# A change to a kernel

A Trainium2 kernel in raw Bass. Each change is traced through the code before it is run; then its result is given, and at the end why.

## The inputs

From the reference program:

~~~python
kernel_name = 'mk_gnn_preln_d1_gnn_r32_c5feb2'
_drawn_inputs = setup_inputs
def setup_inputs(seed: int=0):
    np.random.seed(seed)
    _w = jnp.asarray
    def _rec_inputs():
        import jax
        import jax.numpy as jnp
        _gk = jax.random.key(seed)
        x = -0.000202 + 1 * jax.random.normal(jax.random.fold_in(_gk, 1), (3125, 128), jnp.float32)
        src = jax.random.randint(jax.random.fold_in(_gk, 2), (50000,), 0, 3125, jnp.int32)
        dst = jax.random.randint(jax.random.fold_in(_gk, 3), (50000,), 0, 3125, jnp.int32)
        _o = jnp.argsort(dst, stable=True)
        src = src[_o]
        dst = dst[_o]
        edge_type_16 = jax.random.randint(jax.random.fold_in(_gk, 12), (50000,), 0, 16, jnp.int32)
        node_type_8 = jax.random.randint(jax.random.fold_in(_gk, 13), (3125,), 0, 8, jnp.int32)
        return (x, src, dst, edge_type_16, node_type_8)
    x, src, dst, edge_type_16, node_type_8 = _rec_inputs()
    def _L0_gnn_setup():
        import jax, jax.numpy as jnp
        import numpy as np
        N_NODES = 50000
        N_EDGES = 20000
        D = 128
        N_RELS = 16
        N_NTYPES = 8
        key = jax.random.key(seed)
        ks = jax.random.split(key, 9)
        return {'feats': jax.random.normal(ks[0], (N_NODES, D), dtype=jnp.float32), 'W_edge': jax.random.normal(ks[1], (N_RELS, D, D), dtype=jnp.float32) / np.sqrt(D), 'b_edge': jax.random.normal(ks[2], (N_RELS, D), dtype=jnp.float32) * 0.02, 'W_node': jax.random.normal(ks[3], (N_NTYPES, D, D), dtype=jnp.float32) / np.sqrt(D), 'b_node': jax.random.normal(ks[4], (N_NTYPES, D), dtype=jnp.float32) * 0.02, 'src': jax.random.randint(ks[5], (N_EDGES,), 0, N_NODES, dtype=jnp.int32), 'dst': jax.random.randint(ks[6], (N_EDGES,), 0, N_NODES, dtype=jnp.int32), 'ntypes': jax.random.randint(ks[7], (N_NODES,), 0, N_NTYPES, dtype=jnp.int32), 'etypes': jax.random.randint(ks[8], (N_EDGES,), 0, N_RELS, dtype=jnp.int32)}
    _L0_gnn_all = _L0_gnn_setup()
    _L0_gnn_in = {k: v for k, v in _L0_gnn_all.items() if k in ('W_edge', 'b_edge', 'W_node', 'b_node')}
    del _L0_gnn_all
    return {'x': x, 'src': src, 'dst': dst, 'edge_type_16': edge_type_16, 'node_type_8': node_type_8, 'L0_gnn_W_edge': _L0_gnn_in['W_edge'], 'L0_gnn_b_edge': _L0_gnn_in['b_edge'], 'L0_gnn_W_node': _L0_gnn_in['W_node'], 'L0_gnn_b_node': _L0_gnn_in['b_node']}
def setup_inputs(seed=0):
    import zlib
    import numpy as np
    out = dict(_drawn_inputs(seed))
    spreads = {}
    factors = {'L0_gnn_b_node': 7.548}
    for name, (base, spread) in spreads.items():
        noise = np.random.default_rng([zlib.crc32(name.encode()), seed]).standard_normal(out[name].shape)
        drawn = base * np.exp(spread * noise) if base else spread * noise
        out[name] = jnp.asarray(drawn.astype(out[name].dtype))
    for name, factor in factors.items():
        out[name] = (out[name] * factor).astype(out[name].dtype)
    return out
~~~

## The kernel

This version passes the check below. Parts that the changes do not touch are left out, as marked.

~~~python
import concourse.bass as bass
from concourse import mybir
from contextlib import ExitStack
F32, F16, I32, BF16 = mybir.dt.float32, mybir.dt.float16, mybir.dt.int32, mybir.dt.bfloat16
ALU = mybir.AluOpType
ACT = mybir.ActivationFunctionType
AX = mybir.AxisListType
def gnn_layer(nc, x, src, dst, etype, ntype, w_edge, b_edge, w_node, b_node, out):
    N, D = x.shape
    E = src.shape[0]
    R = w_edge.shape[0]
    K = w_node.shape[0]
    P = 128
    NB = (N + P - 1) // P
    SEG = 8
    NLAST = N - (NB - 1) * P
# ... lines 17 to 25 left out
    PPB = 8
    LATE = 3
    BODY = 4 * PPB
# ... lines 29 to 35 stand in the diff
    assert MID <= 2048
    FETCH_PARTS = ((0, 9), (9, 17), (17, NB))
    assert 2 * (LATE + ITERS * BODY) <= NTF
    PADTYPE = 64
    PER = BODY + 2
    QUADS = (NT + 3) // 4
    WQ = 44
    CB = 7
    CA = 5
    CITERS = QUADS // (2 * CB)
    assert CITERS * 2 * CB == QUADS and 2 * QUADS == PAIRS and CB * WQ <= 512
    CN = NB * P + WQ
    RCW = NB * R * P // P
    PIECES = 3
# ... lines 50 to 56 stand in the diff
    with ctx:
        def sb(name, shape, dt):
            return ctx.enter_context(nc.sbuf_tensor(name, shape, dt))
        def ps(name, shape, dt=F32):
            return ctx.enter_context(nc.psum_tensor(name, shape, dt))
        def sem(name):
            return ctx.enter_context(nc.semaphore(name))
        xs = sb("xs", [P, NB, D], F32)
        hh = sb("hh", [P, NB, 2 * D], F16)
        union_a = sb("union_a", [P, 2 * R * P], F32)
        hf = union_a[:, 0:NB * D].rearrange("p (b d) -> p b d", d=D)
        Sn = union_a[:, :].rearrange("p (q t n) -> p q t n", q=2, t=R)
        union_b = sb("union_b", [P, 2 * R * P], F32)
        MROWS = 3 * CH + 1
# ... lines 71 to 78 stand in the diff
        stats = sb("stats", [P, NB, 6], F32)
        mv = sb("mv", [P, NB, 2], F32)
        rstd = sb("rstd", [P, NB], F32)
# ... lines 82 to 106 left out
        kcol = sb("kcol", [P, 1], F32)
        wmask = sb("wmask", [P, NB, K], F32)
        w_all = sb("w_all", [P, R + K, D], F32)
        bias = sb("bias", [P, D], F32)
        bsel = sb("bsel", [P, NB * P], F32)
        S = sb("S", [P, R, RING + W], F32)
        G = sb("G", [P, 2 * (BODY + LATE), 2 * D], F16)
# ... lines 114 to 118 left out
        count_of = union_b[:, CN:CN + WQ * 2 * CB].bitcast(F16).rearrange("p (n c) -> p n c", n=WQ)
# ... lines 120 to 125 left out
        dg = sb("dg", [P, 2, K, P], F16)
        hN = sb("hN", [P, 2, K, P], F32)
        viol = hN[:, :, :, :].rearrange("p q k n -> p (q k n)")
        bs = sb("bs", [64, 2, P], F32)
        os_ = sb("os", [P, 2, D], F32)
        nt_row = G[:, :, :].rearrange("p s d -> p (s d)").bitcast(I32)[:, 0:NB * P]
        goh = G[:, 8:8 + R * P // (2 * D), :].rearrange("p s d -> p (s d)")
# ... lines 133 to 141 left out
        node_ps = ps("node_ps", [P, K, P])
        out_ps = ps("out_ps", [P, 512])
        node_flat = node_ps[:, :, :].rearrange("p k n -> p (k n)")
# ... lines 145 to 150 stand in the diff
        ntrow_in = sem("ntrow_in")
        consts = sem("consts")
        vstep = sem("vstep")
        var_ready = sem("var_ready")
        std_ready = sem("std_ready")
        rstd_ready = sem("rstd_ready")
        hi_done = sem("hi_done")
        et_out = sem("et_out")
# ... lines 159 to 167 stand in the diff
        h_ready = sem("h_ready")
        h_stored = sem("h_stored")
        src_ready = sem("src_ready")
# ... lines 171 to 174 left out
        zeroed_s = sem("zeroed_s")
        mask_ready = sem("mask_ready")
        cvec = sem("cvec")
        c_oh = sem("c_oh")
        c_mm = sem("c_mm")
        c_out = sem("c_out")
        c_out_v = sem("c_out_v")
# ... lines 182 to 186 left out
        pair_mm = sem("pair_mm")
        s_add = sem("s_add")
        rc_in = [sem("rc_in0"), sem("rc_in1")]
        scaled = sem("scaled")
# ... lines 191 to 193 left out
        zeroed = sem("zeroed")
        dg_ready = sem("dg_ready")
        node_mm = sem("node_mm")
        hn_ready = sem("hn_ready")
        out_mm = sem("out_mm")
        fin = sem("fin")
        os_free = sem("os_free")
        row_in = [sem("row_in0"), sem("row_in1")]
        row_used = sem("row_used")
        count_set = sem("count_set")
        fetch_oh = sem("fetch_oh")
        fetch_mm = sem("fetch_mm")
        fetched = sem("fetched")
# ... lines 207 to 211 left out
        g_mm = sem("g_mm")
        g_blk = sem("g_blk")
# ... lines 214 to 216 left out
        def sp_load_rc(sp, b, p):
            sp.wait_ge(scaled, b + 1)
# ... lines 219 to 223 left out
        def sp_load_row(sp, f, p):
            sp.wait_ge(row_used, f + 1)
# ... lines 226 to 229 left out
        def dve_fetch(dve, b, p, use, part):
            if part == 0:
                dve.wait_ge(row_in[p], (use + 1) * 16)
                nc.vector.tensor_scalar(src_r16[:, p, :], src_row[:, p, :], float(-MID), None,
                                        ALU.add).then_inc(row_used, 1)
                dve.wait_ge(fetch_mm, b + 1)
                dve.wait_ge(row_used, b + 3)
            first, end = FETCH_PARTS[part]
            nc.vector.tensor_tensor(fetch[:, first:end, :],
                                    src_r16[:, p:p + 1, :].to_broadcast([P, end - first, P]),
                                    node_of[:, first:end, :], ALU.is_equal).then_inc(fetch_oh, 1)
        def pe_fetch(pe, b, part):
            pe.wait_ge(fetch_oh, 3 * b + part + 1)
            if part == 0:
                pe.wait_ge(fetched, b + 1)
            for k in range(*FETCH_PARTS[part]):
                last = nc.tensor.matmul(misc[:, 0:2 * D], fetch[:, k, :], hh[:, k, :],
                                        start=(k == 0), stop=(k == NB - 1))
            if part == 2:
                last.then_inc(fetch_mm, 1)
        def act_fetch(act, b):
            act.wait_ge(fetch_mm, b + 2)
            nc.scalar.activation(G[:, 2 * slot_of(fetch_pair(b)) + 1, :], misc[:, 0:2 * D],
                                 ACT.Copy).then_inc(fetched, 1)
# ... lines 254 to 259 left out
        def sp_store(sp, b, p, use, rows=P):
            sp.wait_ge(fin, b + 3)
            sp.dma_start(out[bass.ds(b * P, rows), :], os_[0:rows, p, :]).then_inc(stored[p], 16)
            sp.wait_ge(stored[p], (use + 1) * 16)
            sp.sem_inc(os_free, 1)
        def act_node(act, b, p):
            act.wait_ge(node_mm, b + 1)
            for k in range(K):
                last = nc.scalar.activation(dg[:, p, k, :], id16[:, :], ACT.Copy,
                                            scale=wmask[:, bass.ds(b, 1), k])
            last.then_inc(dg_ready, 1)
# ... lines 271 to 279 stand in the diff
        def act_zero_quarters(act, b, r):
            act.wait_ge(quart, 4 * (b + 1))
            nc.scalar.activation(S[:, :, r * P:(r + 1) * P], zeros3, ACT.Copy).then_inc(zeroed, 1)
        def pe_node(pe, b, p):
            pe.wait_ge(dg_ready, b + 1)
            pe.wait_ge(hn_ready, b + 1)
            for half in range(2):
                kk = slice(half * K // 2, (half + 1) * K // 2)
                for part in range(2):
                    last = nc.tensor.matmul(node_ps[:, kk, :],
                                            hh[:, bass.ds(b, 1), part * D:(part + 1) * D].rearrange("p o d -> p (o d)"),
                                            dg[:, p, kk, :], start=(part == 0), stop=(part == 1))
            last.then_inc(node_mm, 1)
# ... lines 293 to 298 stand in the diff
                nc.tensor.matmul(into[0:rows, 0:D], hN[:, p, k, 0:rows], w_all[:, R + k, :],
                                 start=(k == 0), stop=False)
            nc.tensor.matmul(into[0:rows, 0:D], bs[0:40, p, 0:rows], bias[0:40, :], start=False, stop=False)
        def pe_out_edge(pe, b, p, half, into=None, rows=P):
            into = out_ps if into is None else into
            if half == 0:
                pe.wait_ge(scaled, b + 3)
            for t in range(half * R // 2, (half + 1) * R // 2):
                last = nc.tensor.matmul(into[0:rows, 0:D], Sn[:, p, t, 0:rows], w_all[:, t, :],
                                        start=False, stop=(t == R - 1))
            if half == 1:
                last.then_inc(out_mm, 1)
        def pe_out_quarters(pe, b, p, half, into=None, rows=P):
            into = out_ps if into is None else into
            pe.wait_ge(quart, 4 * b + 2 * half + 2)
            for t in range(half * R // 2, (half + 1) * R // 2):
                last = nc.tensor.matmul(into[0:rows, 0:D], Sn[:, p, t, 0:rows], w_all[:, t, :],
                                        start=False, stop=(t == R - 1))
# ... lines 317 to 323 stand in the diff
                b, v = k // PPB, k % PPB
                if b >= 1 and v in quarter_steps(b - 1):
                    users.append(("quarter", 4 * (b - 1) + quarter_steps(b - 1).index(v)))
                users.append(("pair", LATE + k))
# ... lines 328 to 332 left out
        place = {user: k for k, user in enumerate(users)}
        def bank_of(user):
            return acc[place[user] % 4]
        def added_upto(pair):
            if pair < LATE:
                return pair + 1
            i, u = (pair - LATE) // BODY, (pair - LATE) % BODY
            return LATE + i * PER + u + 1
        def wait_bank(pe, user):
            k = place[user] - 4
            if k >= 0:
                kind, n = users[k]
                if kind == "pair":
# ... lines 346 to 360 left out
        def dve_scale(dve, b, p, r, use, rows=P):
            dve.wait_ge(rc_in[p], (use + 1) * 16)
            dve.wait_ge(out_mm, b + 1)
            if rows == P:
                dve.wait_ge(zeroed, b + 1)
            nc.vector.tensor_tensor(Sn[:, p, :, 0:rows], S[:, :, r * P:r * P + rows], rcb[:, p, :, 0:rows],
                                    ALU.mult).then_inc(scaled, 1)
        def dve_quarter(dve, b, q, adds, rows=P):
            user = ("quarter", 4 * b + q)
            if q == 0:
                dve.wait_ge(out_mm, b + 1)
                if rows == P:
                    dve.wait_ge(zeroed, b + 1)
# ... lines 374 to 379 left out
        def dve_finish(dve, b, p, result=None, rows=P):
            result = out_ps if result is None else result
            dve.wait_ge(out_mm, b + 3)
            dve.wait_ge(os_free, b + 1)
            nc.vector.scalar_tensor_tensor(os_[0:rows, p, :], result[0:rows, 0:D], 0.0,
                                           xs[0:rows, bass.ds(b, 1), :].rearrange("p o d -> p (o d)"),
                                           ALU.max, ALU.add).then_inc(fin, 1)
# ... lines 387 to 403 left out
        def gather(pool, slot, index, done):
            nc.gpsimd.indirect_dma_start(
                out=G[:, slot, :], out_offset=None, in_=h_table[:, :],
                in_offset=bass.IndirectOffsetOnAxis(ap=index, axis=0)).then_inc(done, 16)
        block = ctx.enter_context(nc.Block())
        @block.sync
        def _(sp):
# ... lines 411 to 416 left out
            sp.dma_start(xs[0:NLAST, NB - 1, :], x[(NB - 1) * P:N, :]).then_inc(x_in[4], 16)
            for k, c in enumerate((4, 0, 1, 2, 3)):
                sp.wait_ge(h_ready, k + 1)
                sp.dma_start(h_table[5 * c * P:5 * (c + 1) * P, :].rearrange("(b p) d -> p b d", p=P),
                             hh[:, 5 * c:5 * (c + 1), :]).then_inc(h_stored, 16)
            sp.dma_start(w_all[:, 0:R, :], w_edge.rearrange("t d f -> d t f")).then_inc(w_in, 16)
            sp.dma_start(w_all[:, R:R + K, :], w_node.rearrange("t d f -> d t f")).then_inc(w_in, 16)
            sp.wait_ge(consts, 2)
            sp.dma_start(bias[0:R, :], b_edge[:, :]).then_inc(w_in, 16)
            sp.dma_start(bias[32:32 + K, :], b_node[:, :]).then_inc(w_in, 16)
            sp.wait_ge(flag_ready, 1)
            bad = sp.value_load(flag[0:1, 0:1], min_val=0, max_val=FLAG_MAX)
# ... lines 429 to 442 stand in the diff
                for b in range(NB - 1):
                    if 2 <= b + 1 < NB - 2:
# ... lines 445 to 451 left out
            with sp.Else():
                def one(b, p, use, rows=P):
                    sp.wait_ge(g_rc, b + 1)
                    sp.dma_start(rc_table[bass.ds(b, 1)].rearrange("o t n -> (o t) n"),
# ... lines 456 to 466 left out
        def _(pool):
# ... lines 468 to 483 left out
            nc.gpsimd.iota(kcol[32:64, :], pattern=[[0, 1]], base=0, channel_multiplier=1,
                           allow_small_or_imprecise_dtypes=True).then_inc(consts, 1)
            pool.wait_ge(consts, 6)
# ... lines 487 to 493 stand in the diff
                for a in range(2):
                    gather(pool, 2 * slot_of(j) + a, src_t[:, 2 * j + a:2 * j + a + 1],
# ... lines 496 to 498 left out
            with pool.If(bad < 1):
                for pair in range(LATE, PAIRS):
                    if pair >= SLOTS:
                        pool.wait_ge(pair_mm, BODY + pair - SLOTS + 1)
                        pool.sem_inc(issuing, 1)
                    for a in range(2):
                        if not is_fetched(pair, a):
# ... lines 506 to 519 stand in the diff
            nc.scalar.activation(vv[:, 1, :], vv[:, 1, :], ACT.Sqrt)
            row = 0
            for arr in (src, dst, etype):
                act.dma_start(meta_i[:, row:row + CH - 1, :],
                              arr[0:(CH - 1) * P * P].rearrange("(c p e) -> p c e", p=P, e=P)
                              ).then_inc(meta_in, 16)
                full = NTF - (CH - 1) * P
                act.dma_start(meta_i[0:full, row + CH - 1, :],
                              arr[(CH - 1) * P * P:NTF * P].rearrange("(p e) -> p e", e=P)
                              ).then_inc(meta_in, 16)
                act.dma_start(meta_i[full:full + 1, row + CH - 1, 0:ELAST],
                              arr[NTF * P:E].rearrange("(o e) -> o e", o=1)).then_inc(meta_in, 16)
                row += CH
            act.dma_start(meta_i[0:NB - 1, row, :],
                          ntype[0:(NB - 1) * P].rearrange("(p e) -> p e", e=P)).then_inc(meta_in, 16)
            act.dma_start(meta_i[NB - 1:NB, row, 0:NLAST],
                          ntype[(NB - 1) * P:N].rearrange("(o e) -> o e", o=1)).then_inc(meta_in, 16)
# ... lines 537 to 543 stand in the diff
                last.then_inc(relu_done, 1)
            def high(c):
                act.wait_ge(relu_done, c + 1)
                nc.scalar.activation(hh[:, 5 * c:5 * c + 5, 0:D], hf[:, 5 * c:5 * c + 5, :],
                                     ACT.Copy).then_inc(hi_done, 1)
# ... lines 549 to 558 stand in the diff
            relu(3)
            high(2)
            high(3)
            nc.scalar.activation(src_t[:, :], acc[0][:, 0:TC], ACT.Copy).then_inc(src_ready, 1)
            act.wait_ge(meta_tr, 4)
# ... lines 564 to 571 stand in the diff
            nc.scalar.activation(count_of, iota_w[:, 0:WQ].unsqueeze(2).to_broadcast([P, WQ, 4 * CB]),
                                 ACT.Copy).then_inc(count_set, 1)
            for buf in cnt_q:
                nc.scalar.activation(buf, zcol[0:R, :].to_broadcast([R, CN]), ACT.Copy).then_inc(cnt_zeroed, 1)
# ... lines 576 to 578 left out
            with act.If(bad < 1):
                act.wait_ge(seg_ready, 1)
                act.wait_ge(cnt_zeroed, 2)
                for i in range(CITERS):
                    for q in range(2):
                        batch = 2 * i + q
                        at = windows(quad_i, batch * CB, CA, mybir.EngineType.Activation)
                        act.wait_ge(c_mm, batch + 2)
                        for v in range(CA):
# ... lines 588 to 603 stand in the diff
                body(0, True)
# ... lines 605 to 612 stand in the diff
                        act.wait_ge(g_mm, n + 1)
                        nc.scalar.activation(src_s[:, 0:1], src_t[:, bass.ds(t, 1)],
                                             ACT.Copy).then_inc(g_src, 1)
                def one(b, p):
                    sweep(b)
# ... lines 618 to 623 stand in the diff
                    one(2 * i + 1, 1)
# ... lines 625 to 630 stand in the diff
                for c in range(CH):
                    last = nc.tensor.transpose(acc[a][:, c * P:(c + 1) * P], meta_f[:, a * CH + c, :], id32[:, :])
                last.then_inc(meta_tr, 1)
            nc.tensor.transpose(misc[:, 0:P], meta_f[:, 3 * CH, :], id32[:, :]).then_inc(meta_tr, 1)
# ... lines 635 to 637 left out
            pe.wait_ge(viol_ready, 1)
            pe.wait_ge(et_out, 3)
            nc.tensor.matmul(misc[0:1, 256:257], ones[:, 0:1], nviol[:, 1:2],
# ... lines 641 to 652 stand in the diff
                def count(batch):
                    q = batch % 2
                    pe.wait_ge(c_oh, batch + 1)
                    if batch >= 2:
                        pe.wait_ge(c_out, batch)
                        pe.wait_ge(c_out_v, batch)
# ... lines 659 to 664 left out
                    last.then_inc(c_mm, 1)
                def sums(pair, o):
# ... lines 667 to 673 left out
                    for a, w in ((1, W), (0, W0)):
                        for part in range(2):
                            last = nc.tensor.matmul(window[:, :, 0:w],
                                                    G[:, 2 * g_slot + a, part * D:(part + 1) * D],
                                                    oh[:, o, a, 0:R * w].rearrange("p (t n) -> p t n", n=w),
                                                    start=(a == 1 and part == 0), stop=(a == 0 and part == 1))
                    last.then_inc(pair_mm, 1)
                for j in range(LATE):
# ... lines 682 to 685 left out
                def body(i, first):
                    for u in range(BODY):
                        g, v = u // PPB, u % PPB
                        before = not (first and g == 0)
                        if v == PPB - 1 and before:
                            pe.wait_ge(fetched, 4 * i + g + 1)
# ... lines 692 to 694 left out
                        if first and LATE + u == CITERS:
                            pe.wait_ge(c_out, 2 * CITERS + 1)
                            pe.wait_ge(c_out_v, 2 * CITERS + 1)
# ... lines 698 to 725 left out
            with pe.Else():
                pe.wait_ge(w_in, 64)
                def tile(s, n, first, last_tile):
                    pe.wait_ge(g_rows[s // SEG], (n - s * NT + 1) * 16)
                    pe.wait_ge(g_oh, n + 1)
                    for q in range(4):
                        for part in range(2):
                            nc.tensor.matmul(acc[q][:, :], G[:, 0, part * D:(part + 1) * D],
                                             goh[:, q * 512:(q + 1) * 512],
                                             start=first and part == 0, stop=last_tile and part == 1)
                    nc.tensor.matmul(misc[0:R, 0:P], gt[:, :], gn[:, :],
                                     start=first, stop=last_tile).then_inc(g_mm, 1)
                def one(s, b, p):
                    pe.wait_ge(g_blk, b + 1)
# ... lines 740 to 751 left out
        def _(dve):
            steps = [0]
            def own(ins):
                ins.then_inc(vstep, 1)
                steps[0] += 1
            def settle():
                dve.wait_ge(vstep, steps[0])
            nc.vector.memset(xs[:, NB - 1, :], 0.0)
            nc.vector.memset(vv[:, 1, :], 1.0)
# ... lines 761 to 767 stand in the diff
                    own(nc.vector.bn_stats(stats[:, b, :], xs[:, b, :]))
                settle()
                for b in range(5 * c, 5 * c + 5):
                    own(nc.vector.bn_aggr(mv[:, b, :], stats[:, b, :]))
            def variance(part):
                settle()
                nc.vector.tensor_scalar(vv[:, 0, PARTS[part]], mv[:, PARTS[part], 1], 1e-5, None,
                                        ALU.add).then_inc(var_ready, 1)
            def inverse(part):
                bb = PARTS[part]
                var, r, t = (vv[:, k, bb] for k in range(3))
                dve.wait_ge(var_ready, part + 1)
                dve.wait_ge(std_ready, part + 1)
                own(nc.vector.reciprocal(r, t))
                settle()
                own(nc.vector.scalar_tensor_tensor(t, r, -0.5 * H_SCALE, r, ALU.mult, ALU.mult))
                settle()
                own(nc.vector.tensor_tensor(t, t, var, ALU.mult))
                settle()
                own(nc.vector.scalar_tensor_tensor(rstd[:, bb], t, 1.5 * H_SCALE, r, ALU.add, ALU.mult))
                settle()
                nc.vector.scalar_tensor_tensor(nmr[:, bb], mv[:, bb, 0], -1.0, rstd[:, bb],
                                               ALU.mult, ALU.mult).then_inc(rstd_ready, 1)
            def split(c):
# ... lines 792 to 814 stand in the diff
            settle()
            own(nc.vector.tensor_scalar(hh[:, 20:25, 0:D], hf[:, 20:25, :], 0.0, None, ALU.max))
            settle()
            nc.vector.scalar_tensor_tensor(hh[:, 20:25, D:2 * D], hf[:, 20:25, :], 0.0, hh[:, 20:25, 0:D],
# ... lines 819 to 824 left out
            own(nc.vector.tensor_tensor(rel[:, :].rearrange("p (j a) -> p j a", a=2),
                                        dst_t[:, :].rearrange("p (j a) -> p j a", a=2),
                                        base_b[:, :].unsqueeze(2).to_broadcast([P, TC // 2, 2]), ALU.subtract))
            own(nc.vector.tensor_tensor(relq[:, :].rearrange("p (j a) -> p j a", a=4),
# ... lines 829 to 836 left out
            own(nc.vector.tensor_tensor(viol[:, V2:V3], base_b[:, 0:PAIRS], pair16[:, :], ALU.subtract))
            own(nc.vector.tensor_copy(quad_f[:, :], base_b[:, 0:2 * QUADS:2]))
            settle()
            own(nc.vector.tensor_tensor(viol[:, V3:V4], quad_f[:, 2:QUADS], quad_f[:, 0:QUADS - 2],
                                        ALU.subtract))
            settle()
            def in_range(cols, values, low, high):
                own(nc.vector.tensor_scalar(viol[:, cols], values, -0.5 * (low + high), 2.0 / (high - low + 1),
                                            ALU.add, ALU.mult))
            in_range(slice(0, V1 // 2), rel[:, 0:V1:2], 0, W0 - 1)
            in_range(slice(V1 // 2, V1), rel[:, 1:V1:2], 0, W - 1)
            in_range(slice(V1, V2), relq[:, :], 0, WQ - 1)
            in_range(slice(V2, V3), viol[:, V2:V3], -16 * LATE, AHEAD)
            in_range(slice(V3, V4), viol[:, V3:V4], WQ, 2 * N)
            settle()
            own(nc.vector.tensor_reduce(nviol[:, 0:1], viol[:, 0:V4], AX.X, ALU.max, apply_absolute_value=True))
            settle()
# ... lines 854 to 856 left out
            own(nc.vector.tensor_copy(base_i[:, :], dst_t[0:1, 0:TC:2]))
            own(nc.vector.tensor_copy(quad_i[:, :], dst_t[0:1, 0:4 * QUADS:4]))
            settle()
            own(nc.vector.tensor_scalar(ring_i[:, :], base_i[:, :], RING - 1, None, ALU.bitwise_and))
            dve.wait_ge(et_out, 3)
            own(nc.vector.scalar_tensor_tensor(seg[:, 0:TC:2], et_t[:, 0:TC:2], float(W0), rel[:, 0:TC:2],
                                               ALU.mult, ALU.add))
            settle()
            nc.vector.scalar_tensor_tensor(seg[:, 1:TC:2], et_t[:, 1:TC:2], float(W), rel[:, 1:TC:2],
# ... lines 866 to 881 stand in the diff
                nc.vector.tensor_scalar(ind, count, 1.0, None, ALU.min).then_inc(cvec, 1)
                nc.vector.tensor_scalar(rc, count, 1.0, H_SCALE, ALU.max, ALU.mult).then_inc(cvec, 1)
                dve.wait_ge(cvec, steps_before + 2)
                nc.vector.reciprocal(rc, rc).then_inc(done, 1)
            with dve.If(bad < 1):
                DVE = mybir.EngineType.DVE
                def count_oh(batch, q):
                    c0 = batch * 4 * CB
                    for one_hots, column, n in ((tcnt, et16, R), (ncnt, relq, WQ)):
                        last = nc.vector.tensor_tensor(
                            one_hots[:, q, :, :],
                            column[:, bass.ds(c0, 4 * CB)].unsqueeze(1).to_broadcast([P, n, 4 * CB]),
                            count_of[:, 0:n, :], ALU.is_equal)
                    last.then_inc(c_oh, 1)
                def count_out(batch, at):
                    q = batch % 2
                    for v in range(CA, CB):
                        last = nc.vector.tensor_copy(cnt_q[(q + v) % 2][:, bass.ds(at[v - CA], WQ)],
                                                     count_v[q][:, v * WQ:(v + 1) * WQ])
                    last.then_inc(c_out_v, 1)
                def count_step(batch):
                    at = windows(quad_i, batch * CB + CA, CB - CA, DVE)
                    dve.wait_ge(c_mm, batch + 2)
                    if batch + 2 < 2 * CITERS:
# ... lines 906 to 911 left out
                def onehot(o, cols):
                    for a, width in ((0, R * W0), (1, R * W)):
                        last = nc.vector.tensor_scalar(oh[:, o, a, 0:width], iota_w[:, 0:width], cols[:, a:a + 1],
                                                       None, ALU.is_equal)
                    last.then_inc(oh_ready, 1)
                def add(pair, at, adds):
                    dve.wait_ge(pair_mm, BODY + pair + 1)
                    dve.wait_ge(s_add, adds)
                    span = S[:, :, bass.ds(at, W)]
                    nc.vector.tensor_tensor(span, span,
                                            bank_of(("pair", pair))[:, 0:R * W].rearrange("p (t n) -> p t n", n=W),
                                            ALU.add).then_inc(s_add, 1)
# ... lines 924 to 927 left out
                at = windows(ring_i, 0, LATE, DVE)
                for j in range(LATE):
                    ahead = j + LATE
                    count_step(2 * j)
                    count_step(2 * j + 1)
# ... lines 933 to 957 stand in the diff
                    done = 0
                    for u in range(BODY):
                        pair = LATE + i * BODY + u
                        g, v = u // PPB, u % PPB
                        if u % 4 == 0:
                            at = windows(ring_i, LATE + i * BODY + u, 4, DVE)
                        ahead = pair + 3
# ... lines 965 to 975 stand in the diff
                            dve_quarter(dve, b - 1, quarter_steps(b - 1).index(v), n0 + done)
                        onehot((u + 3) % 4, seg[:, 2 * ahead:2 * ahead + 2])
# ... lines 978 to 981 left out
                        add(pair, at[u % 4], n0 + done)
                        done += 1
                        if u == BODY - 1:
                            dve.wait_ge(zeroed, 4 * i + g + 1)
                            dve.wait_ge(s_add, n0 + done)
                            nc.vector.tensor_tensor(S[:, :, 0:W], S[:, :, 0:W], S[:, :, RING:RING + W],
                                                    ALU.add).then_inc(s_add, 1)
# ... lines 989 to 1001 left out
                for q in range(4):
                    dve_quarter(dve, NB - 2, q, LATE + ITERS * PER)
                add(PAIRS - 1, at[0], LATE + ITERS * PER)
                for q in range(4):
                    dve_quarter(dve, NB - 1, q, LATE + ITERS * PER + 1, NLAST)
                dve_finish(dve, NB - 2, 1)
                dve_finish(dve, NB - 1, 0, misc, NLAST)
            with dve.Else():
                nc.vector.memset(bbase[:, 0:1], 0.0).then_inc(g_vec, 1)
                GV = 6
                def tile(b, t):
                    n = b * NT + t
                    v0 = 1 + b + n * GV
                    def done(k):
                        dve.wait_ge(g_vec, v0 + k)
                    dve.wait_ge(g_mm, n + 1)
                    done(0)
                    d, v, lo, hi, col = (gcol[:, k:k + 1] for k in range(5))
                    nc.vector.tensor_tensor(v, dst_t[:, bass.ds(t, 1)], bbase[:, 0:1],
# ... lines 1021 to 1024 left out
                    nc.vector.scalar_tensor_tensor(col, et_t[:, bass.ds(t, 1)], float(P), v,
                                                   ALU.mult, ALU.add).then_inc(g_vec, 1)
                    done(4)
                    nc.vector.scalar_tensor_tensor(d, col, 1.0, lo, ALU.add, ALU.mult).then_inc(g_vec, 1)
# ... lines 1029 to 1031 left out
                    nc.vector.tensor_scalar(goh[:, :], iota1[:, :], d, None, ALU.is_equal)
                    nc.vector.tensor_scalar(gn[:, :], iota_w[:, 0:P], v, None, ALU.is_equal)
                    nc.vector.tensor_scalar(gt[:, :], iota_w[:, 0:R], et_t[:, bass.ds(t, 1)], None,
                                            ALU.is_equal).then_inc(g_oh, 1)
                def one(b, p, use):
                    with dve.Fori(0, NT) as t:
                        tile(b, t)
                    dve.wait_ge(g_mm, (b + 1) * NT + 1)
                    dve.wait_ge(zeroed, b + 1)
# ... lines 1041 to 1046 left out
                    nc.vector.tensor_scalar(bbase[:, 0:1], bbase[:, 0:1], float(P), None,
                                            ALU.add).then_inc(g_vec, 1)
                    dve.sem_inc(g_blk, 1)
# ... lines 1050 to 1073 left out
~~~

## The check

Each version is built for the chip and then run in the instruction-level simulator with its race detector on. The run must end, and the outputs must be finite and agree with the reference within bounds. A version can fail by a data race, a semaphore race, a deadlock, NaN or inf, wrong values, a read of memory that it has not written, or a refusal by the build. The simulator fills memory that was never written with NaN and refuses most reads of bytes that still belong to an earlier tile.

## Change 1, to the kernel above

~~~diff
--- before.py
+++ after.py
@@ -29,7 +29,7 @@
     ITERS = (PAIRS - LATE) // BODY
     assert PAIRS - LATE - ITERS * BODY == 1 and NB == 4 * ITERS + 1 and R * W <= 512
     AHEAD = 128
-    SLOTS = 12
+    SLOTS = 16
     TURN = 2 * SLOTS
     H_SCALE = 4096.0
     MID = NB * P // 2
@@ -50,7 +50,8 @@
     BLK = R * P
     QT = R // 4
     h_table = nc.dram_tensor("h_table", (NB * P, 2 * D), F16, kind="Internal").ap()
-    cnt_table = nc.dram_tensor("cnt_table", (NB, R, P), F32, kind="Internal").ap()
+    cnt_tables = [nc.dram_tensor(f"cnt_table{q}", (NB, R, P), F32, kind="Internal").ap() for q in range(2)]
+    ind_table = nc.dram_tensor("ind_table", (NB, R, P), F32, kind="Internal").ap()
     rc_table = nc.dram_tensor("rc_table", (NB, R, P), F32, kind="Internal").ap()
     piece_table = nc.dram_tensor("piece_table", (PIECES, NB * BLK), BF16, kind="Internal").ap()
     ctx = ExitStack()
@@ -71,8 +72,8 @@
         meta_i = union_b[:, 0:MROWS * P].bitcast(I32).rearrange("p (c e) -> p c e", e=P)
         meta_f = union_b[:, MROWS * P:2 * MROWS * P].rearrange("p (c e) -> p c e", e=P)
         cnt_q = [union_b[0:R, 0:CN], union_a[0:R, 0:CN]]
-        cnt = cnt_q[0]
         rc_w = union_a[:, CN:CN + RCW]
+        rc_w2 = union_a[:, CN + RCW:CN + 2 * RCW]
         rcb = union_b[:, :].rearrange("p (q t n) -> p q t n", q=2, t=R)
         pieces = union_b[0:PIECES, :].bitcast(BF16).rearrange("p (h c) -> p h c", h=2)
         rc_p = sb("rc_p", [P, PIECES, RCW], BF16)
@@ -145,6 +146,7 @@
         count_a = [misc[0:R, :], node_flat[0:R, 0:512]]
         count_v = [out_ps[0:R, :], node_flat[0:R, 512:1024]]
         xpad_set = sem("xpad_set")
+        row_padded = sem("row_padded")
         x_in = [sem(f"x_in{c}") for c in range(5)]
         meta_in = sem("meta_in")
         w_in = sem("w_in")
@@ -159,9 +161,13 @@
         relu_done = sem("relu_done")
         meta_cast = sem("meta_cast")
         cnt_zeroed = sem("cnt_zeroed")
-        cnt_ready = sem("cnt_ready")
         cnt_moved = sem("cnt_moved")
+        cnt_back = sem("cnt_back")
         ind_ready = sem("ind_ready")
+        ind_moved = sem("ind_moved")
+        ind_in = sem("ind_in")
+        hi_pool = sem("hi_pool")
+        bs_ready = sem("bs_ready")
         meta_tr = sem("meta_tr")
         dst_out = sem("dst_out")
         base_bc = sem("base_bc")
@@ -271,9 +277,10 @@
         def act_node_out(act, b, p):
             act.wait_ge(node_mm, b + 3)
             act.wait_ge(out_mm, b + 1)
-            nc.scalar.activation(bs[0:40, p, :], bsel[0:40, bass.ds(b * P, P)], ACT.Copy)
             nc.scalar.activation(hN[:, p, :, :], node_ps[:, :, :], ACT.Copy,
                                  scale=1.0 / H_SCALE).then_inc(hn_ready, 1)
+        def act_bias(act, b, p):
+            nc.scalar.activation(bs[0:40, p, :], bsel[0:40, bass.ds(b * P, P)], ACT.Copy).then_inc(bs_ready, 1)
         def act_zero(act, b, r):
             act.wait_ge(scaled, b + 3)
             nc.scalar.activation(S[:, :, r * P:(r + 1) * P], zeros3, ACT.Copy).then_inc(zeroed, 1)
@@ -293,6 +300,7 @@
         def pe_out_node(pe, b, p, into=None, rows=P):
             into = out_ps if into is None else into
             pe.wait_ge(hn_ready, b + 2)
+            pe.wait_ge(bs_ready, b + 1)
             if into is out_ps:
                 pe.wait_ge(fin, b + 2)
             for k in range(K):
@@ -317,7 +325,7 @@
             if half == 1:
                 last.then_inc(out_mm, 1)
         def quarter_steps(b):
-            return (2, 3, 4, 5) if b == 0 else (0, 1, 2, 3)
+            return (3, 4, 5, 6) if b == 0 else (0, 1, 2, 3)
         def bank_order():
             users = [("pair", j) for j in range(LATE)]
             for k in range(ITERS * BODY):
@@ -429,14 +437,22 @@
             with sp.If(bad < 1):
                 sp_load_row(sp, 0, 0)
                 sp_load_row(sp, 1, 1)
-                sp.wait_ge(cnt_ready, 1)
-                sp.dma_start(cnt_table.rearrange("b t n -> t b n"),
-                             cnt[:, 0:NB * P].rearrange("t (b n) -> t b n", n=P)).then_inc(cnt_moved, 16)
-                sp.wait_ge(cnt_moved, 16)
+                sp.wait_ge(c_out, 2 * CITERS + 1)
+                sp.wait_ge(c_out_v, 2 * CITERS + 1)
                 wide = "b t n -> (b t n)"
-                sp.dma_start(rc_w, cnt_table.rearrange(wide).rearrange("(p c) -> p c", p=P)).then_inc(cnt_moved, 16)
+                for q in range(2):
+                    sp.dma_start(cnt_tables[q].rearrange("b t n -> t b n"),
+                                 cnt_q[q][:, 0:NB * P].rearrange("t (b n) -> t b n", n=P)).then_inc(cnt_moved, 16)
+                sp.wait_ge(cnt_moved, 32)
+                for q, part in enumerate((rc_w, rc_w2)):
+                    sp.dma_start(part, cnt_tables[q].rearrange(wide).rearrange("(p c) -> p c", p=P)).then_inc(cnt_back, 16)
+                sp.wait_ge(ind_ready, 1)
+                sp.dma_start(ind_table.rearrange(wide).rearrange("(p c) -> p c", p=P), rc_w2).then_inc(ind_moved, 16)
                 sp.wait_ge(rc_ready, 1)
                 sp.dma_start(piece_table.rearrange("k (p c) -> p k c", p=P), rc_p[:, :, :]).then_inc(rc_stored, 16)
+                sp.wait_ge(ind_moved, 16)
+                sp.dma_start(bsel[0:R, :].rearrange("t (b n) -> t b n", n=P),
+                             ind_table.rearrange("b t n -> t b n")).then_inc(ind_in, 16)
                 sp.wait_ge(rc_stored, 16)
                 sp_load_pieces(sp, 0)
                 sp_load_pieces(sp, 1)
@@ -487,7 +503,17 @@
             nc.gpsimd.iota(node_col[:, :], pattern=[[P, NB]], base=-MID, channel_multiplier=1,
                            allow_small_or_imprecise_dtypes=True)
             nc.gpsimd.memset(S[:, :, :], 0.0).then_inc(zeroed_s, 1)
+            pool.wait_ge(meta_in, 16 * 11)
+            nc.gpsimd.tensor_copy(meta_f[:, :, :], meta_i[:, :, :]).then_inc(meta_cast, 1)
             nc.gpsimd.memset(bsel[0:64, :], 0.0).then_inc(zeroed_s, 1)
+            for c in range(2):
+                pool.wait_ge(relu_done, c + 1)
+                nc.gpsimd.tensor_copy(hh[:, 5 * c:5 * c + 5, 0:D], hf[:, 5 * c:5 * c + 5, :]).then_inc(hi_pool, 1)
+            pool.wait_ge(ntrow_in, 16)
+            pool.wait_ge(row_padded, 1)
+            pool.wait_ge(zeroed_s, 2)
+            nc.gpsimd.tensor_scalar(bsel[32:32 + K, :], nt_row[32:32 + K, :], kcol[32:32 + K, :], None,
+                                    ALU.is_equal).then_inc(mask_ready, 1)
             pool.wait_ge(src_ready, 1)
             pool.wait_ge(h_stored, 16 * 5)
             for j in range(LATE):
@@ -506,14 +532,14 @@
                             n = gathers_upto(pair, a)
                             gather(pool, 2 * slot_of(pair) + a, src_t[:, 2 * pair + a:2 * pair + a + 1], landed[n % TURN])
             with pool.Else():
-                pool.wait_ge(mask_ready, 1)
+                pool.wait_ge(mask_ready, 2)
                 for s in range(0, NB, SEG):
                     with pool.Fori(0, min(SEG, NB - s) * NT) as n:
                         pool.wait_ge(g_src, s * NT + n + 1)
                         pool.sem_inc(issuing, 1)
                         gather(pool, 0, src_s[:, 0:1], g_rows[s // SEG])
                         pool.wait_ge(g_rows[s // SEG], (n + 1) * 16)
-        PARTS = [slice(0, 15), slice(15, NB)]
+        PARTS = [slice(0, 10), slice(10, 20), slice(20, NB)]
         @block.scalar
         def _(act):
             act.wait_ge(xpad_set, 1)
@@ -537,7 +563,7 @@
             act.dma_start(nt_row[32:32 + K, 0:N],
                           ntype.rearrange("(o n) -> o n", o=1).to_broadcast([K, N])).then_inc(ntrow_in, 16)
             def relu(c):
-                act.wait_ge(rstd_ready, 1 if c < 3 else 2)
+                act.wait_ge(rstd_ready, c // 2 + 1)
                 for b in range(5 * c, 5 * c + 5):
                     last = nc.scalar.activation(hf[:, b, :], xs[:, b, :], ACT.Relu, scale=rstd[:, b:b + 1],
                                                 bias=nmr[:, b:b + 1])
@@ -549,10 +575,13 @@
             def std(part):
                 act.wait_ge(var_ready, part + 1)
                 nc.scalar.activation(vv[:, 2, PARTS[part]], vv[:, 0, PARTS[part]], ACT.Sqrt).then_inc(std_ready, 1)
+            for s in (zeroed, hn_ready, fetched):
+                act.sem_inc(s, 1)
             std(0)
             relu(0)
             std(1)
             relu(1)
+            std(2)
             relu(2)
             act.wait_ge(meta_tr, 2)
             nc.scalar.activation(dst_t[:, :], acc[1][:, :], ACT.Copy).then_inc(dst_out, 1)
@@ -564,8 +593,6 @@
             nc.scalar.activation(et_t[:, :], acc[2][:, :], ACT.Copy).then_inc(et_out, 1)
             nc.scalar.activation(et16[:, :], acc[2][:, 0:4 * QUADS], ACT.Copy).then_inc(et_out, 1)
             nc.scalar.activation(nt_t[:, :], misc[:, 0:NB], ACT.Copy).then_inc(et_out, 1)
-            for s in (zeroed, hn_ready, fetched):
-                act.sem_inc(s, 1)
             act.wait_ge(consts, 6)
             act.wait_ge(meta_tr, 4)
             act.wait_ge(h_ready, 5)
@@ -588,16 +615,18 @@
                             last = nc.scalar.activation(cnt_q[(q + v) % 2][:, bass.ds(at[v], WQ)],
                                                         count_a[q][:, v * WQ:(v + 1) * WQ], ACT.Copy)
                         last.then_inc(c_out, 1)
-                act.wait_ge(mask_ready, 1)
+                act.wait_ge(mask_ready, 2)
                 act_node(act, 0, 0)
                 nc.scalar.activation(node_of, node_col[:, :].unsqueeze(2).to_broadcast([P, NB, P]),
                                      ACT.Copy).then_inc(count_set, 1)
-                act.wait_ge(ind_ready, 1)
                 def body(i, first):
                     for g in range(4):
                         b = 4 * i + g
                         act_node_out(act, b, g % 2)
                         act_node(act, b + 1, (g + 1) % 2)
+                        if b == 0:
+                            act.wait_ge(ind_in, 16)
+                        act_bias(act, b, g % 2)
                         if b >= 1:
                             act_fetch(act, b - 1)
                             act_zero_quarters(act, b - 1, (g - 1) % 4)
@@ -605,8 +634,9 @@
                 for i in range(1, ITERS):
                     body(i, False)
                 act_node_out(act, NB - 1, 0)
+                act_bias(act, NB - 1, 0)
             with act.Else():
-                act.wait_ge(mask_ready, 1)
+                act.wait_ge(mask_ready, 2)
                 def sweep(b):
                     with act.Fori(0, NT) as t:
                         n = b * NT + t
@@ -618,6 +648,7 @@
                     act_node(act, b, p)
                     act.wait_ge(g_rc, b + 1)
                     act_node_out(act, b, p)
+                    act_bias(act, b, p)
                     act_zero(act, b, p)
                 with act.Fori(0, (NB - 1) // 2) as i:
                     one(2 * i, 0)
@@ -625,6 +656,12 @@
                 one(NB - 1, 0)
         @block.tensor
         def _(pe):
+            for s in (node_mm, out_mm):
+                pe.sem_inc(s, 2)
+            pe.sem_inc(fetch_mm, 1)
+            pe.sem_inc(pair_mm, BODY)
+            for s in (c_mm, g_mm):
+                pe.sem_inc(s, 1)
             pe.wait_ge(consts, 3)
             pe.wait_ge(meta_cast, 1)
             for a in range(3):
@@ -641,12 +678,6 @@
                              start=True, stop=True).then_inc(viol_sum, 1)
             pe.wait_ge(h_ready, 5)
             pe.wait_ge(src_ready, 1)
-            for s in (node_mm, out_mm):
-                pe.sem_inc(s, 2)
-            pe.sem_inc(fetch_mm, 1)
-            pe.sem_inc(pair_mm, BODY)
-            for s in (c_mm, g_mm):
-                pe.sem_inc(s, 1)
             pe.wait_ge(flag_ready, 1)
             bad = pe.value_load(flag[0:1, 0:1], min_val=0, max_val=FLAG_MAX)
             with pe.If(bad < 1):
@@ -761,7 +792,11 @@
             for row, value in ((CH - 1, 0), (2 * CH - 1, N - 1), (3 * CH - 1, PADTYPE), (3 * CH, PADTYPE)):
                 last = nc.vector.memset(meta_i[:, row, :], value)
             last.then_inc(xpad_set, 1)
-            own(nc.vector.memset(nt_row[32:64, N:NB * P], PADTYPE))
+            nc.vector.memset(nt_row[32:64, N:NB * P], PADTYPE).then_inc(row_padded, 1)
+            for s in (scaled, fin, os_free, row_used):
+                dve.sem_inc(s, 2)
+            for s in (c_out, c_out_v, g_blk):
+                dve.sem_inc(s, 1)
             def chunk(c):
                 dve.wait_ge(x_in[c], 32 if c == 4 else 16)
                 for b in range(5 * c, 5 * c + 5):
@@ -792,23 +827,23 @@
                 bb = slice(5 * c, 5 * c + 5)
                 dve.wait_ge(relu_done, c + 1)
                 if c < 2:
-                    own(nc.vector.tensor_copy(hh[:, bb, 0:D], hf[:, bb, :]))
-                    settle()
+                    dve.wait_ge(hi_pool, c + 1)
                 else:
                     dve.wait_ge(hi_done, c - 1)
                 nc.vector.tensor_tensor(hh[:, bb, D:2 * D], hf[:, bb, :], hh[:, bb, 0:D],
                                         ALU.subtract).then_inc(h_ready, 1)
-            for c in range(3):
-                chunk(c)
+            chunk(0)
+            chunk(1)
             variance(0)
+            chunk(2)
+            inverse(0)
             chunk(3)
-            inverse(0)
+            variance(1)
             chunk(4)
-            variance(1)
-            dve.wait_ge(meta_in, 16 * 11)
-            nc.vector.tensor_copy(meta_f[:, :, :], meta_i[:, :, :]).then_inc(meta_cast, 1)
+            variance(2)
             inverse(1)
-            dve.wait_ge(rstd_ready, 2)
+            inverse(2)
+            dve.wait_ge(rstd_ready, 3)
             for b in range(20, 25):
                 own(nc.vector.tensor_scalar(hf[:, b, :], xs[:, b, :], mv[:, b, 0:1], rstd[:, b:b + 1],
                                             ALU.subtract, ALU.mult))
@@ -866,16 +901,9 @@
                                            ALU.mult, ALU.add).then_inc(seg_ready, 1)
             own(nc.vector.tensor_tensor(wmask[:, :, :], nt_t[:, :].unsqueeze(2).to_broadcast([P, NB, K]),
                                         iota_w[:, 0:K].unsqueeze(1).to_broadcast([P, NB, K]), ALU.is_equal))
-            dve.wait_ge(ntrow_in, 16)
-            dve.wait_ge(zeroed_s, 2)
-            own(nc.vector.tensor_scalar(bsel[32:32 + K, :], nt_row[32:32 + K, :], kcol[32:32 + K, :], None,
-                                        ALU.is_equal))
             settle()
             dve.sem_inc(mask_ready, 1)
-            for s in (scaled, fin, os_free, row_used):
-                dve.sem_inc(s, 2)
-            for s in (c_out, c_out_v, g_blk):
-                dve.sem_inc(s, 1)
+            dve.wait_ge(zeroed_s, 2)
             dve.wait_ge(flag_ready, 1)
             bad = dve.value_load(flag[0:1, 0:1], min_val=0, max_val=FLAG_MAX)
             def rc_of(rc, ind, count, steps_before, done):
@@ -933,25 +961,21 @@
                     onehot(j, seg[:, 2 * ahead:2 * ahead + 2])
                     add(j, at[j], j)
                 def counts_sum():
-                    dve.wait_ge(c_out, 2 * CITERS + 1)
-                    dve.wait_ge(c_out_v, 2 * CITERS + 1)
-                    nc.vector.tensor_tensor(cnt[:, 0:NB * P], cnt[:, 0:NB * P], cnt_q[1][:, 0:NB * P],
-                                            ALU.add).then_inc(cnt_ready, 1)
-                def counts_present():
-                    dve.wait_ge(cnt_ready, 1)
-                    nc.vector.tensor_scalar(bsel[0:R, :], cnt[:, 0:NB * P], 1.0, None, ALU.min).then_inc(ind_ready, 1)
+                    dve.wait_ge(cnt_back, 32)
+                    nc.vector.tensor_tensor(rc_w, rc_w, rc_w2, ALU.add).then_inc(cvec, 1)
+                    dve.wait_ge(cvec, 1)
+                    nc.vector.tensor_scalar(rc_w2, rc_w, 1.0, None, ALU.min).then_inc(ind_ready, 1)
                 def counts_inverse():
-                    dve.wait_ge(cnt_moved, 32)
                     nc.vector.tensor_scalar(rc_w, rc_w, 1.0, H_SCALE, ALU.max, ALU.mult).then_inc(cvec, 1)
-                    dve.wait_ge(cvec, 1)
+                    dve.wait_ge(cvec, 2)
                     nc.vector.reciprocal(rc_w, rc_w).then_inc(cvec, 1)
-                    dve.wait_ge(cvec, 2)
+                    dve.wait_ge(cvec, 3)
                     nc.vector.tensor_copy(rc_p[:, 0, :], rc_w).then_inc(cvec, 1)
-                    dve.wait_ge(cvec, 3)
+                    dve.wait_ge(cvec, 4)
                     nc.vector.tensor_tensor(rc_w, rc_w, rc_p[:, 0, :], ALU.subtract).then_inc(cvec, 1)
-                    dve.wait_ge(cvec, 4)
+                    dve.wait_ge(cvec, 5)
                     nc.vector.tensor_copy(rc_p[:, 1, :], rc_w).then_inc(cvec, 1)
-                    dve.wait_ge(cvec, 5)
+                    dve.wait_ge(cvec, 6)
                     nc.vector.tensor_tensor(rc_p[:, 2, :], rc_w, rc_p[:, 1, :], ALU.subtract).then_inc(rc_ready, 1)
                 def body(i, first):
                     n0 = LATE + i * PER
@@ -965,11 +989,8 @@
                         if first and LATE + u < CITERS:
                             count_step(2 * (LATE + u))
                             count_step(2 * (LATE + u) + 1)
-                        if first and LATE + u == CITERS:
+                        if first and LATE + u == CITERS + 2:
                             counts_sum()
-                        if first and LATE + u == CITERS + 1:
-                            counts_present()
-                        if first and LATE + u == CITERS + 3:
                             counts_inverse()
                         b = 4 * i + g
                         if b >= 1 and v in quarter_steps(b - 1):
~~~

### Trace

1. Hunks in order.
- `SLOTS` 12 to 16, `TURN` 32: G slots, `landed`.
- DRAM: `cnt_tables[0..1]` and `ind_table` replace `cnt_table`.
- `rc_w2` is new in `union_a`; `cnt` goes.
- New semaphores `row_padded`, `cnt_back`, `ind_moved`, `ind_in`, `hi_pool`, `bs_ready`.
- The `bs` copy moves into `act_bias`; `pe_out_node` waits `bs_ready`.
- `quarter_steps(0)` becomes (3,4,5,6).
- SP: both `cnt_q` go out and back, then the indicator goes through `ind_table` into `bsel[0:16]`.
- Pool gains the `meta_f` cast, `hh` high copies for c=0,1, and the `bsel[32:40]` compare.
- `mask_ready` waits become 2; `PARTS` has three parts.
- ACT, PE and DVE initial `sem_inc`s move to the start.
- DVE: chunk order, `counts_sum`, `cvec` numbers, and both count functions at one step.

2. Constants. NB=25, so ITERS=6, BODY=32, PAIRS=3+192+1=196, QUADS=98, CITERS=7, CN=3244, RCW=400. E=50000 gives 391 tiles, so CH=4 and MROWS=13.

3. Space. `union_a` has 4096 columns. `rc_w` is 3244:3644 and `rc_w2` is 3644:4044, inside the tensor and clear of `cnt_q[1]` (0:3244). It overlaps `Sn[:,1]` (2048:4096), taken up in step 9. G has 2*(32+3)=70 slots and 16 pairs need 32. Six semaphores are added, one removed, and `landed` grows by about 8.

4. Statistics. Parts are blocks 0:10, 10:20, 20:25. `variance(0)` follows chunks 0,1, `variance(1)` follows chunk 3, `variance(2)` follows chunk 4, each starting with `settle()`. ACT runs std0, relu0 (rstd≥1), std1, relu1 (≥1), std2, relu2 (≥2), relu3 (≥2). DVE `inverse(1)` needs std1, which needs `variance(1)`, issued earlier; `inverse(2)` needs std2, which follows relu1 and needs only `variance(2)`. Increments of each semaphore come from one engine. No cycle forms.

5. Pool cast. It waits `meta_in` 176, eleven DMAs, each issued after `xpad_set`. It writes `meta_f`, columns 1664:3328 of `union_b`, and PE waits `meta_cast`. `tensor_copy` int32 to fp32 in SBUF is a listed GpSimd operation, with no PSUM operand. `zeroed_s` still gets S first, then `bsel`.

6. High copies. Pool waits `relu_done` c+1, writes `hh[:, 5c:5c+5, 0:D]`, and raises `hi_pool`. `split(c)` waits `relu_done` and `hi_pool` before it reads those columns, and `h_ready` then covers both halves for the SP store. ACT overwrites `hf` (`cnt_q[1]` zeroing) after `act.wait_ge(h_ready, 5)`, which lies behind `hi_pool` 2. Could Pool block ACT? relu0 and relu1 need nothing from Pool; `meta_tr` needs `meta_cast`, raised before the relu waits. Rounding differences in the fp16 cast are absorbed by the low half `hf - hi`.

7. `bsel[32:40]` on Pool. Readers of `nt_row`: columns 0:N come from `ntrow_in` 16, columns N:3200 from `row_padded` 1; both are waited. The memset is waited by `zeroed_s` 2, and `kcol` by the printed `pool.wait_ge(consts, 6)`. All operands start at partition 32 with an fp32 pointer scalar. Whether the build takes `is_equal` with an int32 input on GpSimd, the Trainium skill does not say; the shapes and memories are legal. `nt_row` aliases G, about slots 0 to 12. The first gathers follow on the Pool queue with waits only on `src_ready` and `h_stored`, so is the read of `nt_row` finished before a gather writes slot 0? Formerly the reader was DVE. Lines 496 to 498 are left out, and no printed wait on `mask_ready` precedes the LATE gathers. The Trainium skill, "GPSIMD Engine Reference", warns that consecutive Pool instructions are not a barrier between cores. The descriptors are made by cores 0 and 1 while core 2 serves partitions 32 to 47. This stays open as a possible write-after-read race. The old code had no printed order there either: DVE read `nt_row` late, and Pool's LATE gathers had no wait on it. That suggests the prologue slots avoid `nt_row`, which spans 12800 bytes, 25 slots of 512 bytes, correcting the figure above. With `slot_of` unseen, a modulo of 16 pairs would reach slots 0 to 31; in the `If` branch Pool has passed `flag_ready`, many semaphore hops later than its compare but not formally chained to it.

8. `mask_ready`. Two engines increment it, and every printed wait is now 2, the full total. A wait of 1 in left-out lines would be ambiguous; none is printed.

9. Counts. SP waits `c_out` and `c_out_v` 15 (1 initial plus 14 batches), stores both buffers, waits `cnt_moved` 32, and loads with `cnt_back` 32: full totals. Flat order (b t n) is the same on both loads and for `ind_table`. DVE: add (cvec 1), wait 1, min into `rc_w2` raising `ind_ready`. Next `tensor_scalar(rc_w, rc_w, ...)` overwrites `rc_w`, which the min just read, without a wait: a same-engine write after read. The DVE queue is strict FIFO, and the measured hazard is read after write; its own read of `rc_w` is covered by `cvec` 1. Remaining waits 2 to 6 match five increments. `Sn` overwrite: quarters of block 0 write `Sn[:,0]` at pairs with g=1, v=3..6, needing pieces loaded after `rc_stored`. `Sn[:,1]` covers `rc_w2`, read by the `ind_table` DMA. SP waits `ind_moved` 16 before `sp_load_pieces`, and quarters depend on those pieces, so the order holds. `pieces` aliases `cnt_q[0]`, whose store finished at `cnt_moved` 32.

10. Timing of `counts_sum`. `LATE+u==9` gives u=6. It needs DVE's `c_out_v` 15, reached at u=3, and ACT's 14 batches, which need only `c_mm`. `act_node(0)` follows. PE at u=4 waits the same values. DVE sums u≤5 need nothing later.

11. `act_bias`. For b=0: node_out(0), node(1) waiting `node_mm` 2 (initial), then `ind_in` 16, bias. `ind_in` needs `rc_ready`, raised at DVE u=6, independent of PE's output stage. The `bsel[0:16]` DMA follows Pool's memset through DVE `zeroed_s` 2 and `ind_ready`. Reuse of `bs[:,p]`: `act_node_out` waited `out_mm` b+1, so block b-2's matmuls are done. `bs_ready` b+1 has no initial increment, matching bias b. For b=1, `act_node(2)` waits `node_mm` 3, already met; bias(1) precedes fetch(0). In the tail bias(24) is present. PE's position of `pe_out_node` is left out; `dg` for b+1 is now issued before bias b, which removes rather than adds a dependency.

12. Early `sem_inc`s. All precede any instruction increments on those semaphores and any wait that counts on them, and PE's fetches follow its own `flag_ready` wait.

13. Weighing. No fault is certain on the printed lines. The possible ones rank: Pool's `nt_row` read against the gathers into G, then a build refusal of the GpSimd compare, then the unwaited `rc_w` rewrite. The riskiest new data path, `rc_w2` against `Sn[:,1]`, is closed by `sp.wait_ge(ind_moved, 16)`. A pass is the likelier result, with a data race next.

Verdict before the run: it passes the check (chance of passing: 57 in 100).

### Result

The version failed with a data race.

~~~text
RaceCondition: Serialization hazard (Pool instruction with Q7 core 2 reading SBUF partitions 32-47 then Pool instruction with Q7 core 0 reading SBUF partitions 32-47): the earlier instruction is Pool instruction #21 and engine Pool is only synchronized with Pool instructions through #19 when the current instruction issues; two Q7 cores both reading, or both writing, the same 16 SBUF partitions at the same time can corrupt data and hang the Pool engine (seen on trn2 hardware). Make the Pool engine wait for the earlier instruction's completion before it issues the current one.
Earlier instruction:
I-372 :  PL TensorCopy wait:S[relu_done]>=2 out=[dt.float16@hh_set+1280:[[6400, 128], [256, 5], [1, 128]]] in=[dt.float32@union_a_set+640:[[4096, 128], [1, 640]]]  update:S[hi_pool]++1
Current instruction:
I-376 :  PL TensorScalarPtr wait:S[zeroed_s]>=2 out=[dt.float32@bsel_set+102400:[[3200, 8], [1, 3200]]] in=[dt.int32@G_set+286720:[[8960, 8], [1, 3200]], dt.float32@kcol_set+32:[[1, 8], [1, 1]]] op0=AluOpType.is_equal reverse0=False op1=AluOpType.bypass reverse1=False apply_transpose=False is_tensor_scalar_addr=False is_scalar_tensor_tensor=False is_tensor_tensor_scan=False negate_second_output=False  update:S[mask_ready]++1
~~~

## Trying a fix

The message pairs I-372, Pool instruction #21, with I-376. I-372 is the c=1 copy from `hf` to `hh`: it starts at partition 0, so core 2 reads partitions 32-47. I-376, the `bsel[32:32 + K, :]` compare, starts at partition 32, so core 0 reads them. The change put both on Pool. The compare waits for `ntrow_in`, `row_padded` and `zeroed_s` 2; the last covers Pool only through #19, the `bsel` memset. Nothing waits for the copies' `hi_pool` increments. The repair must supply `hi_pool` 2 before the compare; keeping DVE out of that compare preserves the change. The other added Pool compute instructions start at partition 0. The compare's own completion is likewise unwaited before the branch's gathers, whose slots may cover `nt_row`; `mask_ready` 2 closes that.

~~~diff
--- before.py
+++ after.py
@@ -510,4 +510,5 @@
                 pool.wait_ge(relu_done, c + 1)
                 nc.gpsimd.tensor_copy(hh[:, 5 * c:5 * c + 5, 0:D], hf[:, 5 * c:5 * c + 5, :]).then_inc(hi_pool, 1)
+            pool.wait_ge(hi_pool, 2)
             pool.wait_ge(ntrow_in, 16)
             pool.wait_ge(row_padded, 1)
@@ -524,4 +525,5 @@
             bad = pool.value_load(flag[0:1, 0:1], min_val=0, max_val=FLAG_MAX)
             with pool.If(bad < 1):
+                pool.wait_ge(mask_ready, 2)
                 for pair in range(LATE, PAIRS):
                     if pair >= SLOTS:
~~~

Both copies raise `hi_pool`, so 2 is its full total and proves the second copy finished before the compare issues. No deadlock follows, since the copies need only `relu_done`. `mask_ready` 2 needs the compare and DVE's increment, which on the printed lines needs no gather of the branch. The remaining risk is a second fault hidden so far: the prologue gathers, the wider `SLOTS`, the refilled `bsel`, or a count in the rearranged queues. A pass is more likely than not. Chance of passing: 76 in 100.

The patched version failed with a data race.

~~~text
RaceCondition: Serialization hazard (Pool instruction with Q7 core 0 reading SBUF partitions 32-47 then Pool instruction with Q7 core 2 reading SBUF partitions 32-47): the earlier instruction is Pool instruction #22 and engine Pool is only synchronized with Pool instructions through #21 when the current instruction issues; two Q7 cores both reading, or both writing, the same 16 SBUF partitions at the same time can corrupt data and hang the Pool engine (seen on trn2 hardware). Make the Pool engine wait for the earlier instruction's completion before it issues the current one.
Earlier instruction:
[cut]
~~~

### A second try, on top of the first

The run shows the first fault gone: Pool is now synchronized through #21, the c=1 copy. The first patch fell short one instruction later. Instruction #22 is the `bsel[32:32 + K, :]` compare, whose core 0 reads partitions 32-47. Before a later Pool instruction whose core 2 reads them, nothing waits for #22. The message is cut before both instructions; as no other Pool compute is printed, the later one is likely a prologue gather reading `src_t`, since the `mask_ready` wait stands only at the branch. Moving the compare to Pool set this off too. The repair must supply the compare's completion directly behind it. A third `hi_pool` increment, waited by Pool and followed by `sem_inc(mask_ready, 1)`, does so without a wait for DVE, and makes the branch's wait superfluous.

~~~diff
--- before.py
+++ after.py
@@ -515,5 +515,7 @@
             pool.wait_ge(zeroed_s, 2)
             nc.gpsimd.tensor_scalar(bsel[32:32 + K, :], nt_row[32:32 + K, :], kcol[32:32 + K, :], None,
-                                    ALU.is_equal).then_inc(mask_ready, 1)
+                                    ALU.is_equal).then_inc(hi_pool, 1)
+            pool.wait_ge(hi_pool, 3)
+            pool.sem_inc(mask_ready, 1)
             pool.wait_ge(src_ready, 1)
             pool.wait_ge(h_stored, 16 * 5)
@@ -525,5 +527,4 @@
             bad = pool.value_load(flag[0:1, 0:1], min_val=0, max_val=FLAG_MAX)
             with pool.If(bad < 1):
-                pool.wait_ge(mask_ready, 2)
                 for pair in range(LATE, PAIRS):
                     if pair >= SLOTS:
~~~

Pool waits for its own compare before anything later on its queue, so both the core hazard and a gather's overwrite of `nt_row` are closed. `mask_ready` still totals 2 and carries the compare's completion. The third `hi_pool` increment comes after the two that DVE's waits count, so it races with neither. No new cycle arises. What remains is a fault elsewhere that these early messages hid, in the counts path or the wider slots; a pass remains likelier. Chance of passing: 80 in 100.

The patched version passed the check.

The pass shows no further fault in what this run executed; no chip ran the patched version. The patch cures the second hazard. The `hi_pool` 2 wait cures the first. Given up is the overlap of the compare with the copies before it and with what follows it on Pool. Naming a prologue gather as the later instruction rests on the printed lines, since the message is cut before both instructions. "Nothing waits for the copies' `hi_pool` increments" is false: `dve.wait_ge(hi_pool, c + 1)` does; Pool had no such wait.

## Why change 1 failed

The deciding rule comes from the messages: two Q7 cores must not both read, or both write, the same 16 partitions at once, even where the instructions share no tensor. The Trainium skill, "GPSIMD Engine Reference", agrees that consecutive Pool instructions are no barrier.

The rule holds on both sides of the compare. A wait in front of it leaves it unordered against the next Pool instruction, whose cores may again be counted from another start partition.

In the passing kernel the compare ran on DVE, where no Q7 core is involved. The messages say that two such cores at once can corrupt data and hang the Pool engine, as seen on trn2; no chip run of this kernel is shown.

The trace in hindsight. Step 7 examined the right instruction but took "core 2 serves partitions 32 to 47" for it. The first message gives that range to core 0: the cores are counted from the operand's start partition, here 32. Neither step 6 nor step 7 compared it with the preceding Pool copies. Behind the compare step 7 did quote the warning about cores, but weighed it only as a write after read on `nt_row`; the second message shows that the cores themselves clash there as well.

Step 13's "No fault is certain on the printed lines" did not hold, since the missing wait for the copies stands in the printed lines. Its verdict of a pass was wrong, and its list leaves out both core hazards.

Of the other suspicions, the patched version closes the `nt_row` read against the gathers with `pool.wait_ge(hi_pool, 3)`; whether that was a fault alone was not run. The build accepted the GpSimd `is_equal`. The unwaited `rc_w` rewrite of step 9 remains in the patched version, which passed.

To carry over. When a Pool compute instruction is added or moved, count the Q7 cores of it and of its neighbours on Pool, each from its operand's start partition. Where two different cores would both read, or both write, the same 16 partitions, check that Pool waits for the earlier instruction's completion before it issues the later one, even where they share no tensor.
